# A change to a kernel

A Trainium2 kernel in Tile for eight cores. Each change is traced through the code before it is run; then its result is given, and at the end why.

## The inputs

From the reference program:

~~~python
kernel_name = 'mk_seq_postln_d1_jaxref_r8_a51fd0'
~~~

The reference program's inputs, by name, type and shape, before any split over the cores:

~~~text
L0_attn_x: bfloat16 [4, 1024, 128]
L0_attn_w_aq: bfloat16 [128, 8, 128]
L0_attn_w_ak: bfloat16 [128, 8, 128]
L0_attn_w_av: bfloat16 [128, 8, 128]
L0_attn_w_ao: bfloat16 [8, 128, 128]
L0_ffn_w1_w: bfloat16 [512, 128]
L0_ffn_w1_s: bfloat16 [512]
L0_ffn_w2_w: bfloat16 [512, 128]
L0_ffn_w2_s: bfloat16 [512]
L0_ffn_h1_w: bfloat16 [512, 512]
L0_ffn_h1_s: bfloat16 [512]
L0_ffn_h2_w: bfloat16 [512, 512]
L0_ffn_h2_s: bfloat16 [512]
L0_ffn_w3_w: bfloat16 [128, 512]
L0_ffn_w3_s: bfloat16 [128]
~~~

## The kernel

This version passes the check below.

~~~python
import numpy as np
import ml_dtypes
from contextlib import ExitStack
import concourse.bass as bass
from concourse import mybir
from concourse.libnrt import (
    PhysicalAddress,
    get_dma_mask_from_physical,
    logical_to_physical_core_id,
)
F32 = mybir.dt.float32
BF16 = mybir.dt.bfloat16
ACT = mybir.ActivationFunctionType
ALU = mybir.AluOpType
ENG = mybir.EngineType
NH = 4
T = 1024
EPS = 1e-5
ALL = ("core_a", "core_b", "hbm")
CHUNKS = {"W": (0, 4), "U": (4, 2), "V": (6, 2)}
def input_shard_spec():
    spec = {
        "L0_attn_x": (("core_a", "core_b"), None, None),
        "L0_attn_w_aq": (None, "hbm", None),
        "L0_attn_w_ak": (None, "hbm", None),
        "L0_attn_w_av": (None, "hbm", None),
        "L0_attn_w_ao": ("hbm", None, None),
    }
    for n in ("w1", "w2", "h1", "h2", "w3"):
        spec[f"L0_ffn_{n}_w"] = (ALL, None)
        spec[f"L0_ffn_{n}_s"] = (ALL,)
    return spec
def _tables():
    pos = np.arange(T, dtype=np.float64)
    freq = np.power(10000.0, -np.arange(64, dtype=np.float64) / 64)
    ang = freq[:, None] * pos[None, :]
    cos = np.cos(ang)
    sin = np.sin(ang)
    tab = np.zeros((128, 2, 2, 512), np.float64)
    for half in range(2):
        for row in (0, 64):
            tab[row : row + 64, half, 0] = cos[:, half * 512 : half * 512 + 512]
            tab[row : row + 64, half, 1] = sin[:, half * 512 : half * 512 + 512]
    pair = np.zeros((128, 2, 128))
    for r in range(8):
        for a in range(16):
            pair[r * 16 + a, 0, (r // 2) * 16 + a] = 1
            pair[r * 16 + a, 1, 64 + (r // 2) * 16 + a] = 1
    small = np.concatenate([np.eye(128), pair.reshape(128, 256)], axis=1)
    bf = ml_dtypes.bfloat16
    return np.ascontiguousarray(tab.reshape(128, 2048)).astype(bf), small.astype(bf)
def _score_tiles(q0, nq):
    tiles = []
    cur, width = [], 0
    off = [(J, max(0, J + 1 - q0)) for J in range(q0 + nq - 1)]
    for J, i0 in sorted(off, key=lambda p: p[1]):
        w = (nq - i0) * 128
        for t in tiles:
            if t[1] + w <= 512:
                t[0].append((J, i0, nq - i0, t[1]))
                t[1] += w
                break
        else:
            tiles.append([[(J, i0, nq - i0, 0)], w])
    diag = [(q0 + i, i, 1, i * 128) for i in range(nq)]
    if nq * 128 + tiles[-1][1] <= 512:
        short = tiles.pop()
        tiles.append([diag + [(J, i0, n, c + nq * 128) for J, i0, n, c in short[0]], nq * 128 + short[1]])
    else:
        tiles.append([diag, nq * 128])
    return tiles[-1:] + tiles[:-1]
def kernel(tc, ins, outs):
    nc = tc.nc
    out = outs[0]
    x = ins["L0_attn_x"]
    tab_np, small_np = _tables()
    tab_d = nc.inline_tensor(tab_np, name="rope_tab")
    small_d = nc.inline_tensor(small_np, name="small_tab")
    V, G = nc.vector, nc.gpsimd
    es = ExitStack()
    with es:
        const = es.enter_context(tc.tile_pool(name="const", bufs=1))
        work = es.enter_context(tc.tile_pool(name="work", bufs=2))
        dram = es.enter_context(tc.tile_pool(name="dram", bufs=1, space=bass.MemoryType.DRAM))
        ps_s = es.enter_context(tc.tile_pool(name="ps_s", bufs=2, space=bass.MemoryType.PSUM))
        ps_r = es.enter_context(tc.tile_pool(name="ps_r", bufs=4, space=bass.MemoryType.PSUM))
        rx, snd, fin, gat = {}, {}, {}, {}
        for c, (q0, nq) in CHUNKS.items():
            rx[c] = const.tile([128, nq, 128], BF16, name=f"rx{c}")
            snd[c] = const.tile([128, nq, 128], BF16, name=f"snd{c}")
        for g in range(2):
            fin[g] = const.tile([128, 2, 128], BF16, name=f"fin{g}")
            gat[g] = dram.tile([4, 512, 128], BF16, name=f"gat{g}")
        wmine = const.tile([128, 704], BF16, name="wmine")
        wall = const.tile([128, 8, 704], BF16, name="wall")
        cc = es.enter_context(
            tc.collective(
                replica_groups=[list(range(8))],
                shared_outs=[*(t[:] for t in rx.values()), *(t[:] for t in gat.values()), wall[:]],
                sems=6,
            )
        )
        sem_rx = dict(zip("WUV", cc.sems[0:3]))
        sem_gat = cc.sems[3:5]
        sem_w = cc.sems[5]
        small = const.tile([128, 384], BF16, name="small")
        tab = const.tile([128, 2, 2, 512], BF16, name="tab")
        xn = const.tile([128, 8, 128], BF16, name="xn")
        wq = const.tile([128, 512], BF16, name="wq")
        wk = const.tile([128, 512], BF16, name="wk")
        wv = const.tile([128, 512], BF16, name="wv")
        wo = const.tile([128, 4, 128], BF16, name="wo")
        w12 = const.tile([128, 128], BF16, name="w12")
        h12 = const.tile([128, 512], BF16, name="h12")
        w3n = const.tile([16, 512], BF16, name="w3n")
        s12 = const.tile([128, 1], BF16, name="s12")
        sh12 = const.tile([128, 1], BF16, name="sh12")
        s3 = const.tile([16, 1], BF16, name="s3")
        ident = small[:, 0:128]
        xr = x[0].rearrange("(k p) m -> p k m", p=128)
        col = lambda n: ins[f"L0_ffn_{n}_s"][:].rearrange("(p o) -> p o", o=1)
        nc.sync.dma_start(out=xn[:, 0:4], in_=xr[:, 0:4])
        nc.scalar.dma_start(out=wk[:], in_=ins["L0_attn_w_ak"][:].rearrange("m h d -> m (h d)"))
        nc.sync.dma_start(out=small[:, 0:128], in_=small_d[:, 0:128])
        nc.scalar.dma_start(out=wq[:], in_=ins["L0_attn_w_aq"][:].rearrange("m h d -> m (h d)"))
        nc.sync.dma_start(out=tab[:, 0], in_=tab_d[:, 0:1024])
        nc.sync.dma_start(out=wv[:], in_=ins["L0_attn_w_av"][:].rearrange("m h d -> m (h d)"))
        nc.sync.dma_start(out=wo[:], in_=ins["L0_attn_w_ao"][:].rearrange("h d m -> d h m"))
        nc.sync.dma_start(out=xn[:, 4:8], in_=xr[:, 4:8])
        nc.sync.dma_start(out=tab[:, 1], in_=tab_d[:, 1024:2048])
        nc.sync.dma_start(out=h12[0:64], in_=ins["L0_ffn_h1_w"][:])
        nc.sync.dma_start(out=h12[64:128], in_=ins["L0_ffn_h2_w"][:])
        nc.sync.dma_start(out=w12[0:64], in_=ins["L0_ffn_w1_w"][:])
        nc.sync.dma_start(out=w12[64:128], in_=ins["L0_ffn_w2_w"][:])
        nc.sync.dma_start(out=w3n[:], in_=ins["L0_ffn_w3_w"][:])
        nc.sync.dma_start(out=small[:, 128:384], in_=small_d[:, 128:384])
        warm = const.tile([128, 512], BF16, name="warm")
        V.memset(warm[:], 0.0)
        warm_f = const.tile([128, 1], F32, name="warm_f")
        nc.scalar.activation(out=warm_f[:], in_=warm[:, 0:1], func=ACT.Exp)
        mhalf = const.tile([128, 2, 1], F32, name="mhalf")
        G.memset(mhalf[:], -0.5)
        vp = const.tile([128, 8, 4, 130], BF16, name="vp")
        G.memset(vp[:, :, :, 128:130], 1.0)
        with nc.allow_non_contiguous_dma(reason="small scale vectors"):
            G.dma_start(out=s12[0:64], in_=col("w1"))
            G.dma_start(out=s12[64:128], in_=col("w2"))
            G.dma_start(out=sh12[0:64], in_=col("h1"))
            G.dma_start(out=sh12[64:128], in_=col("h2"))
            G.dma_start(out=s3[:], in_=col("w3"))
        def warmup(n):
            pt = ps_s.tile([128, 1024], F32, name="pwarm", tag="s")
            for _ in range(n):
                nc.tensor.matmul(pt[:, 0:512], lhsT=warm[:, 0:128], rhs=warm[:], start=True, stop=True)
        xT = const.tile([128, 1024], BF16, name="xT")
        rot = {
            kind: [const.tile([128, 2, 1024], BF16, name=f"{kind}r{p}") for p in range(2)] for kind in "qk"
        }
        weo = {kind: const.tile([128, 2, 2, 2, 64], BF16, name=f"weo{kind}") for kind in "kq"}
        for kind, raw in (("k", wk), ("q", wq)):
            w5 = raw[:].rearrange("m (p hh eo d) -> m p eo hh d", p=2, hh=2, eo=2)
            for p in range(2):
                V.tensor_copy(weo[kind][:, p], w5[:, p])
        wvT = const.tile([128, 512], BF16, name="wvT")
        wvo = const.tile([128, 512], BF16, name="wvo")
        def evac(eng, out, in_):
            if eng is V:
                V.tensor_copy(out, in_)
            else:
                nc.scalar.copy(out=out, in_=in_)
        def xpose(hf, eng):
            pt = ps_r.tile([128, 512], BF16, name="pt", tag="r")
            for k in range(4):
                nc.tensor.transpose(pt[:, k * 128 : k * 128 + 128], xn[:, hf * 4 + k, :], ident)
            evac(eng, xT[:, hf * 512 : hf * 512 + 512], pt[:])
        def rope(kind, p, hf, eng=None, eng2=None):
            rhs = xT[:, hf * 512 : hf * 512 + 512]
            ab = work.tile([128, 2, 512], BF16, name="ab", bufs=3)
            t = work.tile([128, 2, 2, 512], BF16, name="ropet", bufs=3)
            def part(eo):
                def go():
                    pr = ps_r.tile([128, 512], F32, name="pr", tag="r")
                    nc.tensor.matmul(
                        pr[:], lhsT=weo[kind][:, p, eo].rearrange("m a d -> m (a d)"), rhs=rhs, start=True, stop=True
                    )
                    evac(eng if eo == 0 else eng2, ab[:, eo, :], pr[:])
                    V.tensor_tensor(
                        out=t[:, eo],
                        in0=ab[:, eo, :].rearrange("p (o n) -> p o n", o=1).to_broadcast([128, 2, 512]),
                        in1=tab[:, hf],
                        op=ALU.mult,
                    )
                    if eo == 1:
                        dst = rot[kind][p]
                        c = slice(hf * 512, hf * 512 + 512)
                        V.tensor_tensor(out=dst[:, 0, c], in0=t[:, 0, 0], in1=t[:, 1, 1], op=ALU.subtract)
                        G.tensor_tensor(out=dst[:, 1, c], in0=t[:, 1, 0], in1=t[:, 0, 1], op=ALU.add)
                return go
            return [part(0), part(1)]
        def vprep():
            pt = ps_r.tile([128, 512], BF16, name="pt", tag="r")
            for h in range(4):
                nc.tensor.transpose(pt[:, h * 128 : h * 128 + 128], wv[:, h * 128 : h * 128 + 128], ident)
            nc.scalar.copy(out=wvT[:], in_=pt[:])
        def vprep2():
            pw = ps_r.tile([128, 512], F32, name="pw", tag="r")
            for h in range(4):
                nc.tensor.matmul(
                    pw[:, h * 128 : h * 128 + 128], lhsT=wvT[:, h * 128 : h * 128 + 128], rhs=wo[:, h, :], start=True, stop=True
                )
            nc.scalar.copy(out=wvo[:], in_=pw[:])
        def vproj(k, eng=None):
            def go():
                pv_ = ps_r.tile([128, 512], F32, name="pvp", tag="r")
                nc.tensor.matmul(pv_[:], lhsT=xT[:, k * 128 : k * 128 + 128], rhs=wvo[:], start=True, stop=True)
                evac(eng, vp[:, k, :, 0:128], pv_[:].rearrange("p (h d) -> p h d", h=4))
            return go
        w12s = const.tile([128, 128], BF16, name="w12s")
        h12s = const.tile([128, 512], BF16, name="h12s")
        w3s = const.tile([16, 512], BF16, name="w3s")
        def wscale():
            V.tensor_scalar(out=w12s[:], in0=w12[:], scalar1=s12[:], scalar2=None, op0=ALU.mult)
            for dst, src, sc in ((h12s, h12, sh12), (w3s, w3n, s3)):
                V.tensor_scalar(
                    out=dst[:].rearrange("p (k R j) -> p k R j", k=4, R=8),
                    in0=src[:].rearrange("p (R k j) -> p k R j", k=4, R=8),
                    scalar1=sc[:],
                    scalar2=None,
                    op0=ALU.mult,
                )
        def wpose():
            pt = ps_r.tile([128, 704], BF16, name="ptw", tag="r")
            nc.tensor.transpose(pt[:, 0:128], w12s[:], ident)
            for k in range(4):
                nc.tensor.transpose(pt[:, 128 + k * 128 : 256 + k * 128], h12s[:, k * 128 : k * 128 + 128], ident)
            for k in range(4):
                nc.tensor.transpose(pt[:, 640 + k * 16 : 656 + k * 16], w3s[:, k * 128 : k * 128 + 128], small[0:16, 0:16])
            V.tensor_copy(wmine[:].rearrange("p (j n) -> p n j", j=16), pt[:].rearrange("p (n j) -> p n j", j=16))
            inc = cc.remote_dma_broadcast_einops(wall[:], wmine[:], remote_sem=sem_w, repeat="R p n -> S p R n")
            cc.wait_inc(sem_w, inc, acquire=[wall[:]])
        wallv = wall[:].rearrange("p R (j n) -> p n (R j)", j=16)
        def w_l1(which, c):
            return wallv[:, which * 4 + c, :]
        def w_h(which, k, c):
            return wallv[:, 8 + k * 8 + which * 4 + c, :]
        def w_o(k):
            return wallv[:, 40 + k, :]
        acc = {c: const.tile([128, nq, 128], F32, name=f"acc{c}") for c, (q0, nq) in CHUNKS.items()}
        def attn(c, p):
            q0, nq = CHUNKS[c]
            tiles = _score_tiles(q0, nq)
            P = work.tile([128, 4, 2, 512], BF16, name="P", bufs=2)
            qr, kr = rot["q"][p], rot["k"][p]
            where = {}
            spieces = []
            for n, (items, width) in enumerate(tiles):
                for J, i0, ni, o in items:
                    for i in range(ni):
                        where[J, i0 + i] = (n, o + i * 128)
                def score(n=n, items=items, width=width):
                    ps = ps_s.tile([128, 2, 512], F32, name="ps", tag="s")
                    for J, i0, ni, o in items:
                        for eo in range(2):
                            for hh in range(2):
                                rows = slice(hh * 64, hh * 64 + 64)
                                qc = (q0 + i0) * 128
                                nc.tensor.matmul(
                                    ps[:, hh, o : o + ni * 128],
                                    lhsT=kr[rows, eo, J * 128 : J * 128 + 128],
                                    rhs=qr[rows, eo, qc : qc + ni * 128],
                                    start=(eo == 0),
                                    stop=(eo == 1),
                                )
                    nc.scalar.activation(
                        out=P[:, n, :, 0:width], in_=ps[:, :, 0:width], func=ACT.Exp, scale=1.0 / 128
                    )
                    if n == 0:
                        dg = P[:, n, :, 0 : nq * 128].rearrange("p h (b i) -> p h b i", i=128)
                        G.affine_select(
                            out=dg,
                            in_=dg,
                            pattern=[[0, 2], [0, nq], [1, 128]],
                            compare_op=ALU.is_ge,
                            fill=0.0,
                            base=0,
                            channel_multiplier=-1,
                        )
                spieces.append(score)
            def pvpart(hh, i0):
                def go():
                    pv = ps_r.tile([128, 2, 256], F32, name="pv", tag="r")
                    h = 2 * p + hh
                    for s in range(2):
                        last = q0 + i0 + s
                        for J in range(last + 1):
                            n, o = where[J, i0 + s]
                            nc.tensor.matmul(
                                pv[:, s, 0:129],
                                lhsT=P[:, n, hh, o : o + 128],
                                rhs=vp[:, J, h, 0:129],
                                start=(J == 0),
                                stop=(J == last),
                            )
                    rinv = work.tile([128, 2, 1], F32, name="rinv")
                    V.reciprocal(rinv[:], pv[:, :, 128:129])
                    tmp = work.tile([128, 2, 128], F32, name="tmp", bufs=3)
                    V.tensor_tensor(
                        out=tmp[:], in0=pv[:, :, 0:128], in1=rinv[:].to_broadcast([128, 2, 128]), op=ALU.mult
                    )
                    ac = acc[c][:, i0 : i0 + 2, :]
                    if h == 0:
                        V.scalar_tensor_tensor(
                            out=ac, in0=xn[:, q0 + i0 : q0 + i0 + 2, :], scalar=0.5, in1=tmp[:], op0=ALU.mult, op1=ALU.add
                        )
                    elif h == 3:
                        V.tensor_tensor(out=snd[c][:, i0 : i0 + 2, :], in0=ac, in1=tmp[:], op=ALU.add)
                    else:
                        G.tensor_tensor(out=ac, in0=ac, in1=tmp[:], op=ALU.add)
                return go
            return spieces, [pvpart(hh, i0) for hh in range(2) for i0 in range(0, nq, 2)]
        def a2a(c):
            inc = cc.remote_dma_broadcast_einops(
                rx[c][:], snd[c][:], remote_sem=sem_rx[c], rearrange="R (S a) k m -> S (R a) k m"
            )
            cc.wait_inc(sem_rx[c], inc, acquire=[rx[c][:]])
        def layernorm(src, dst, nt):
            st = work.tile([128, 2, 6], F32, name="st")
            mv = work.tile([128, 2, 2], F32, name="mv")
            for t in range(nt):
                V.bn_stats(out=st[:, t, :], in_=src[:, t, :])
                V.bn_aggr(out=mv[:, t, :], in_=st[:, t, :])
            ve = work.tile([128, 2, 1], F32, name="ve")
            V.tensor_scalar(out=ve[:, 0:nt], in0=mv[:, 0:nt, 1:2], scalar1=EPS, scalar2=None, op0=ALU.add)
            rstd = work.tile([128, 2, 1], F32, name="rstd")
            G.tensor_tensor(out=rstd[:, 0:nt], in0=ve[:, 0:nt], in1=mhalf[:, 0:nt], op=ALU.pow)
            for t in range(nt):
                V.tensor_scalar(
                    out=dst[:, t, :], in0=src[:, t, :], scalar1=mv[:, t, 0:1], scalar2=rstd[:, t, :], op0=ALU.subtract, op1=ALU.mult
                )
        def ffn(c):
            q0, nq = CHUNKS[c]
            nt = nq // 2
            N = nt * 128
            S = {}
            def f_in():
                p1 = ps_r.tile([128, nt, 128], F32, name="p1", tag="r")
                rv = rx[c][:].rearrange("p (t o) m -> p t o m", o=2)
                for o in range(2):
                    nc.tensor.matmul(
                        p1[:], lhsT=small[:, 128 + o * 128 : 256 + o * 128], rhs=rv[:, :, o, :], start=(o == 0), stop=(o == 1)
                    )
                S["y"] = work.tile([128, nt, 128], BF16, name=f"y{c}")
                layernorm(p1, S["y"], nt)
            def f_t():
                pt = ps_r.tile([128, N], BF16, name="pt", tag="r")
                for t in range(nt):
                    nc.tensor.transpose(pt[:, t * 128 : t * 128 + 128], S["y"][:, t, :], ident)
                S["yT"] = work.tile([128, N], BF16, name=f"yT{c}")
                V.tensor_copy(S["yT"][:], pt[:])
                S["h"] = work.tile([128, 4, N], BF16, name=f"h0{c}")
            kk = 4 // nt
            parts = 2 if c == "V" else 1
            step = kk // parts
            def f_l1(k0):
                def go():
                    ab = ps_s.tile([128, 2, kk, N], F32, name="pab", tag="s")
                    for h in range(parts):
                        for which in range(2):
                            for k in range(h * step, h * step + step):
                                nc.tensor.matmul(
                                    ab[:, which, k, :], lhsT=w_l1(which, k0 + k), rhs=S["yT"][:], start=True, stop=True
                                )
                    for h in range(parts):
                        ks = slice(h * step, h * step + step)
                        th = work.tile([128, step, N], F32, name=f"th{step}")
                        nc.scalar.activation(out=th[:], in_=ab[:, 0, ks], func=ACT.Tanh, scale=0.5)
                        V.scalar_tensor_tensor(out=th[:], in0=th[:], scalar=1.0, in1=ab[:, 0, ks], op0=ALU.add, op1=ALU.mult)
                        V.scalar_tensor_tensor(
                            out=S["h"][:, k0 + h * step : k0 + h * step + step, :],
                            in0=th[:],
                            scalar=0.5,
                            in1=ab[:, 1, ks],
                            op0=ALU.mult,
                            op1=ALU.mult,
                        )
                return go
            def f_h(which):
                def go():
                    ph = ps_s.tile([128, 4, N], F32, name="ph", tag="s")
                    hn = work.tile([128, 4, N], BF16, name=f"h{which + 1}{c}")
                    w = 4 // parts
                    def first(o, k):
                        return k == 0 and (parts == 1 or o == 0)
                    def end(o, k):
                        return k == 3 and (parts == 1 or o == 3)
                    for kh in range(parts):
                        for o in range(4):
                            for k in range(kh * w, kh * w + w):
                                nc.tensor.matmul(
                                    ph[:, o, :], lhsT=w_h(which, k, o), rhs=S["h"][:, k, :], start=first(o, k), stop=end(o, k)
                                )
                    for oh in range(parts):
                        os_ = slice(oh * w, oh * w + w)
                        nc.scalar.activation(out=hn[:, os_], in_=ph[:, os_], func=ACT.Gelu)
                    S["h"] = hn
                return go
            def f_out():
                po = ps_r.tile([128, nt, 128], F32, name="po", tag="r")
                for t in range(nt):
                    for k in range(4):
                        nc.tensor.matmul(
                            po[:, t, :], lhsT=S["h"][:, k, t * 128 : t * 128 + 128], rhs=w_o(k), start=(k == 0), stop=(k == 3)
                        )
                z = work.tile([128, nt, 128], F32, name=f"z{c}")
                V.tensor_tensor(out=z[:], in0=po[:], in1=S["y"][:], op=ALU.add)
                if c == "W":
                    layernorm(z, fin[0], nt)
                    gather(0)
                else:
                    layernorm(z, fin[1][:, "UV".index(c) : "UV".index(c) + 1, :], 1)
                    if c == "V":
                        gather(1)
            return [f_in, f_t, *[f_l1(k0) for k0 in range(0, 4, kk)], f_h(0), f_h(1), f_out]
        def gather(g):
            sem = sem_gat[g]
            for arm in tc.SwitchCoreId([ENG.Pool, ENG.SP]):
                r = arm.logical % 8
                dst_phys = logical_to_physical_core_id(arm.logical - r, arm.node_id_4, trn_type="TRN2")
                pa = PhysicalAddress.from_phys(dst_phys, node_id=arm.node_id_4)
                mask = get_dma_mask_from_physical(arm.pa.phys, dst_phys)
                dv = gat[g][:].rearrange("b (t o c a) m -> c o b a t m", t=2, o=2, c=8, a=16)[r]
                cc.remote_dma(
                    dv, fin[g][:], remote_sem=sem, pid=pa.pnc, routing_id=pa.rid, dma_engine_mask=mask
                )
                if r == 0:
                    total = 0
                    for rr in range(8):
                        sp = logical_to_physical_core_id(arm.logical + rr, arm.node_id_4, trn_type="TRN2")
                        total += bin(get_dma_mask_from_physical(sp, dst_phys)).count("1")
                    cc.wait_inc(sem, total, acquire=[gat[g][:]])
                    ov = out[:, g * 512 : g * 512 + 512, :].rearrange("b (s r) m -> s b (r m)", s=16)
                    iv = gat[g][:].rearrange("b (s r) m -> s b (r m)", s=16)
                    nc.sync.dma_start(out=ov, in_=iv)
        def run(*fs):
            for f in fs:
                f()
        warmup(6)
        xpose(0, None)
        ropes = {(k, p, hf): rope(k, p, hf, None, V if p else None) for hf in range(2) for p in range(2) for k in "kq"}
        (sw0, pw0), (sw1, pw1) = attn("W", 0), attn("W", 1)
        (su0, pu0), (su1, pu1) = attn("U", 0), attn("U", 1)
        (sv0, pv0), (sv1, pv1) = attn("V", 0), attn("V", 1)
        fw, fu, fv = ffn("W"), ffn("U"), ffn("V")
        vps = [vproj(k, (None, V)[k in (5, 7)]) for k in range(8)]
        R = ropes
        run(*R["k", 0, 0], *R["q", 0, 0])
        xpose(1, None)
        vprep()
        run(*R["k", 0, 1])
        vprep2()
        run(R["q", 0, 1][0], sw0[0], R["q", 0, 1][1], vps[0], sw0[1], vps[1], sw0[2], vps[2], vps[3])
        run(R["k", 1, 0][0], su0[0], pw0[0], R["k", 1, 0][1], vps[4], su0[1], pw0[1], R["q", 1, 0][0], su0[2])
        run(R["q", 1, 0][1], vps[5], pw0[2], pw0[3], sw1[0], pu0[0], R["k", 1, 1][0], sw1[1], pu0[1], R["k", 1, 1][1])
        run(sw1[2], sv0[0], vps[6], pw1[0], R["q", 1, 1][0], sv0[1], pw1[1], R["q", 1, 1][1], vps[7], pw1[2], sv0[2], pw1[3])
        a2a("W")
        run(sv0[3], pv0[0], su1[0], wscale, wpose, su1[1], pv0[1], su1[2])
        with tc.manual_schedule(engines={ENG.PE}):
            run(sv1[0], pu1[0], fw[0], sv1[1], pu1[1])
            a2a("U")
            run(sv1[2], fw[1], fw[2], sv1[3], fw[3], pv1[0], fu[0])
            with tc.high_priority():
                run(pv1[1])
                a2a("V")
            run(fw[4], fu[1], fu[2])
            with tc.high_priority():
                fv[0]()
            run(fw[5])
            with tc.high_priority():
                run(*fv[1:3])
            run(fu[3], fw[6], fu[4])
            with tc.high_priority():
                run(fv[3])
            run(fu[5])
            with tc.high_priority():
                run(*fv[4:6])
~~~

## The check

Each version is built for the chip and then run in the instruction-level simulator with its race detector on. The run must end, and the outputs must be finite and agree with the reference within bounds. A version can fail by a data race, a semaphore race, a deadlock, NaN or inf, wrong values, a read of memory that it has not written, or a refusal by the build. The simulator fills memory that was never written with NaN and refuses most reads of bytes that still belong to an earlier tile. Tile gives a tile its slot at its first write; tiles of one tag take their slots in the order in which the code first writes them, while other ready work may be reordered; a deadlock over slots is found when the kernel is built. The race detector takes semaphore waits and drains, with what follows from them, as order. Queue order serves between TensorE's matmuls and transposes, except in the row-tile case below; on another engine it does not order a compute instruction's write after an earlier compute instruction's read, whatever the distance. It also counts as data races, when nothing orders them, two engines on one PSUM bank and 32-partition quadrant, reads included; two matmuls from different row tiles of one tiling mode into one bank and quadrant; and two Pool instructions in which different Q7 cores both read or both write the same 16 partitions, the cores being counted from each operand's start partition. A wait on an engine's compute instruction covers its earlier compute instructions. Most reads of SBUF or PSUM bytes last written under another tensor's name are refused, padding included.

## Change 1, to the kernel above

~~~diff
--- before.py
+++ after.py
@@ -173,7 +173,7 @@
             for k in range(4):
                 nc.tensor.transpose(pt[:, k * 128 : k * 128 + 128], xn[:, hf * 4 + k, :], ident)
             evac(eng, xT[:, hf * 512 : hf * 512 + 512], pt[:])
-        def rope(kind, p, hf, eng=None, eng2=None):
+        def rope(kind, p, hf, eng=None, eng2=None, add=G):
             rhs = xT[:, hf * 512 : hf * 512 + 512]
             ab = work.tile([128, 2, 512], BF16, name="ab", bufs=3)
             t = work.tile([128, 2, 2, 512], BF16, name="ropet", bufs=3)
@@ -194,7 +194,7 @@
                         dst = rot[kind][p]
                         c = slice(hf * 512, hf * 512 + 512)
                         V.tensor_tensor(out=dst[:, 0, c], in0=t[:, 0, 0], in1=t[:, 1, 1], op=ALU.subtract)
-                        G.tensor_tensor(out=dst[:, 1, c], in0=t[:, 1, 0], in1=t[:, 0, 1], op=ALU.add)
+                        add.tensor_tensor(out=dst[:, 1, c], in0=t[:, 1, 0], in1=t[:, 0, 1], op=ALU.add)
                 return go
             return [part(0), part(1)]
         def vprep():
@@ -249,7 +249,7 @@
         def attn(c, p):
             q0, nq = CHUNKS[c]
             tiles = _score_tiles(q0, nq)
-            P = work.tile([128, 4, 2, 512], BF16, name="P", bufs=2)
+            P = work.tile([128, 4, 2, 512], BF16, name="P", bufs=4)
             qr, kr = rot["q"][p], rot["k"][p]
             where = {}
             spieces = []
@@ -315,7 +315,7 @@
                     elif h == 3:
                         V.tensor_tensor(out=snd[c][:, i0 : i0 + 2, :], in0=ac, in1=tmp[:], op=ALU.add)
                     else:
-                        G.tensor_tensor(out=ac, in0=ac, in1=tmp[:], op=ALU.add)
+                        (V if c == "V" and h == 2 else G).tensor_tensor(out=ac, in0=ac, in1=tmp[:], op=ALU.add)
                 return go
             return spieces, [pvpart(hh, i0) for hh in range(2) for i0 in range(0, nq, 2)]
         def a2a(c):
@@ -444,30 +444,35 @@
         def run(*fs):
             for f in fs:
                 f()
-        warmup(6)
-        xpose(0, None)
-        ropes = {(k, p, hf): rope(k, p, hf, None, V if p else None) for hf in range(2) for p in range(2) for k in "kq"}
-        (sw0, pw0), (sw1, pw1) = attn("W", 0), attn("W", 1)
-        (su0, pu0), (su1, pu1) = attn("U", 0), attn("U", 1)
-        (sv0, pv0), (sv1, pv1) = attn("V", 0), attn("V", 1)
-        fw, fu, fv = ffn("W"), ffn("U"), ffn("V")
-        vps = [vproj(k, (None, V)[k in (5, 7)]) for k in range(8)]
-        R = ropes
-        run(*R["k", 0, 0], *R["q", 0, 0])
-        xpose(1, None)
-        vprep()
-        run(*R["k", 0, 1])
-        vprep2()
-        run(R["q", 0, 1][0], sw0[0], R["q", 0, 1][1], vps[0], sw0[1], vps[1], sw0[2], vps[2], vps[3])
-        run(R["k", 1, 0][0], su0[0], pw0[0], R["k", 1, 0][1], vps[4], su0[1], pw0[1], R["q", 1, 0][0], su0[2])
-        run(R["q", 1, 0][1], vps[5], pw0[2], pw0[3], sw1[0], pu0[0], R["k", 1, 1][0], sw1[1], pu0[1], R["k", 1, 1][1])
-        run(sw1[2], sv0[0], vps[6], pw1[0], R["q", 1, 1][0], sv0[1], pw1[1], R["q", 1, 1][1], vps[7], pw1[2], sv0[2], pw1[3])
-        a2a("W")
-        run(sv0[3], pv0[0], su1[0], wscale, wpose, su1[1], pv0[1], su1[2])
         with tc.manual_schedule(engines={ENG.PE}):
-            run(sv1[0], pu1[0], fw[0], sv1[1], pu1[1])
+            R = {
+                (k, p, hf): rope(k, p, hf, None, V if p and k == "k" else None, G if k == "k" or p else V)
+                for hf in range(2)
+                for p in range(2)
+                for k in "kq"
+            }
+            (sw0, pw0), (sw1, pw1) = attn("W", 0), attn("W", 1)
+            (su0, pu0), (su1, pu1) = attn("U", 0), attn("U", 1)
+            (sv0, pv0), (sv1, pv1) = attn("V", 0), attn("V", 1)
+            fw, fu, fv = ffn("W"), ffn("U"), ffn("V")
+            vps = [vproj(k, (None, V)[k in (0, 1)]) for k in range(8)]
+            warmup(7)
+            xpose(0, None)
+            run(*R["k", 0, 0], *R["q", 0, 0])
+            xpose(1, None)
+            vprep()
+            run(*R["k", 0, 1])
+            vprep2()
+            run(sw0[0], *R["q", 0, 1], sw0[1], sw0[2], vps[0], vps[1], vps[2], vps[3])
+            run(su0[0], pw0[0], R["k", 1, 0][0], su0[1], pw0[1], R["k", 1, 0][1], pw0[2], su0[2], R["q", 1, 0][0])
+            run(pw0[3], sv0[0], R["q", 1, 0][1], vps[4], vps[5], pu0[0], sv0[1], R["k", 1, 1][0], pu0[1])
+            run(sw1[0], R["k", 1, 1][1], vps[6], sw1[1], R["q", 1, 1][0], sw1[2], vps[7], pw1[0], pw1[1])
+            run(sv0[2], R["q", 1, 1][1], pw1[2], pw1[3], sv0[3])
+            a2a("W")
+            wscale()
+            run(su1[0], pv0[0], su1[1], wpose, pv0[1], su1[2], sv1[0], pu1[0], fw[0], sv1[1], pu1[1])
             a2a("U")
-            run(sv1[2], fw[1], fw[2], sv1[3], fw[3], pv1[0], fu[0])
+            run(sv1[2], fw[1], sv1[3], fw[2], pv1[0], fw[3], fu[0])
             with tc.high_priority():
                 run(pv1[1])
                 a2a("V")
~~~

### Trace

1. Hunks in order.
- `rope` gains `add=G`; the sum into `dst[:, 1, c]` runs on `add`, so VectorE or Pool. It touches `rot` and tag `ropet`.
- Tag `P` goes from 2 to 4 slots of 4·2·512·2 = 8192 B.
- The `acc` add for chunk V, h = 2 moves from Pool to VectorE.
- The main sequence moves inside `tc.manual_schedule(engines={ENG.PE})`. Warmup becomes 7, the rope, vproj and score pieces are reordered, `wscale` and `wpose` shift, and the evacuation engines of ropes and vproj change. It touches tags `s`, `r`, `P`, `ab`, `ropet`, `tmp` and `rinv`, and the order around `a2a("W")`.
- In the later run `fw[2]` and `fw[3]` move relative to `sv1[3]` and `pv1[0]`.

2. `add.tensor_tensor(out=dst[:, 1, c], in0=t[:, 1, 0], in1=t[:, 0, 1], op=ALU.add)`. The expression `G if k == "k" or p else V` gives VectorE only for q with p = 0, on both halves. Both inputs are bf16 in SBUF and start at partition 0, so two inputs from different quadrants do not occur. `t[:, 1, 0]` is written at eo = 1 and `t[:, 0, 1]` at eo = 0, both by VectorE multiplies. Is the VectorE read after the VectorE write ordered? The Trainium skill's VectorE page says the pipeline drain alone does not make such a read safe. Here every operand is a pool tile, for which Tile records the dependency and generates the semaphore; the neighbouring subtract already has the same form. Closed.

3. The `acc` add for V, h = 2: `ac` is an F32 slice of `acc["V"]` and `tmp` is F32, both in SBUF. The update is in place with identical patterns, and `tensor_tensor` has no mode that splits one tensor over two ports. The h = 1 writer is Pool (`pv0[1]`), a tracked cross-engine dependency. The h = 3 reader is VectorE in `pv1[1]`. The operands are legal.

4. SBUF space. `const` comes to about 68 KiB: `rot` 16 KiB, `wall` 11 KiB, `vp` 8.1 KiB, `rx`/`snd` 4 KiB, `acc` 4 KiB, `tab` 4 KiB, the rest small. `work` has P 32 KiB, `ropet` 12 KiB, `ab` 6 KiB, the h tiles about 24 KiB, `th` 8 KiB and a few more. The sum is near 160 KiB, against about 208 KiB usable. It fits with a wide margin.

5. P slots. Are more than four P tiles open at once? First writes in code order are W0 (`sw0[0]`), U0 (`su0[0]`), V0 (`sv0[0]`), W1 (`sw1[0]`), U1 (`su1[0]`), V1 (`sv1[0]`). U1 is the fifth and needs W0's slot; W0's last read is in `pw0[3]`, ahead of `sv0[0]`. V1 is the sixth and needs U0's slot; its last read is in `pu0[1]`, ahead of `sw1[0]`. No PE instruction waits for a release that its own fixed order puts later.

6. Score tiles by hand.
- W: off-diagonal widths 384, 256 and 128 pack to 512 and 256. The diagonal is 512 wide and stands alone, so 3 tiles.
- U: four widths of 256 and one of 128 pack to 512, 512 and 128. The last merges with the 256 diagonal, so 3 tiles.
- V: six of 256 and one of 128 give three 512s plus 128 merged with the diagonal, so 4 tiles, equal to P's dimension of 4.

The indices `sw[0..2]`, `su[0..2]` and `sv[0..3]` all exist and each runs once per p.

7. Are the scores' operands written first? `sw0` reads q and k blocks 0 to 3, which lie wholly in half 0, so its move ahead of `R["q", 0, 1]` is harmless. `su0` and `sv0` need `k,0,1` and `q,0,1`, both complete by then. `sw1[0]` needs `k,1,0` and `q,1,0`; `R["q", 1, 0][1]` is in the preceding run. `su1[0]` needs `k,1,1`, finished after `sw1[0]`, and `q,1,1`, whose part 1 runs with `sv0[2]`. Every read has its writer earlier.

8. Are the PV operands written first? `pw0[0]` follows `sw0[0..2]` and `vps[0..3]`. `pu0[0]` needs vp blocks up to 5; `vps[4], vps[5]` stand just before it, and `su0[2]` a run earlier. `pw1[0]` follows `sw1[2]`. `pv0[0]` needs vp 6 and 7 and `sv0[3]`; all three precede. `pu1[0]` follows `su1[2]`, and `pv1[0]` follows `sv1[3]`. Column 128 of `vp` comes from the Pool memset to 1.0.

9. The `acc` chain for W: `pw0[0..1]` write it, `pw0[2..3]` and `pw1[0..1]` add to it, and `pw1[2..3]` write `snd["W"]`. All stand before `a2a("W")`. U closes with `pu1[1]` before `a2a("U")`, and V with `pv1[1]` before `a2a("V")`.

10. PSUM slots under a fixed PE order. `ps_s` has 2 slots of 2 banks and `ps_r` has 4 of 1, so 8 banks in all. All tiles of tags `s` and `r` are first written by PE in code order. Could a consumer depend on later PE work? Each `ps` is released by its exp, each `pr` and `pvp` by its copy, and each `pv` by its VectorE reads. Those need only `tmp`, `rinv`, `ab`, `t` or P slots, whose holders are released by earlier code. At most one rope is open between its parts, against 3 slots of `ab` and `ropet`. No slot cycle forms.

11. Bank conflicts. Score matmuls use row tiles 0 and 64, with `ps[:, hh, ...]` at 2048 B per hh, so each row tile has its own bank. Reuse of the slot keeps hh on the same bank and follows the ACT read. The seventh warmup matmul uses the whole array on the first slot. `vps[0]` and `vps[1]` now evacuate through VectorE; the tile has a bank to itself, and the sole reader follows the tracked matmul.

12. Collectives. The order stays `a2a("W")`, weight broadcast, `a2a("U")`, `a2a("V")`, `gather(0)`, `gather(1)`. Each has its own semaphore and one `wait_inc` with the same increment as before. Could a core wait before its own send? Each send is coded before its wait, and no send of W depends on a received value. `fw[0]` reads `rx["W"]` after its acquire, and `fw[2]` reads `wall` after `wpose`. How the builder places the wait on an engine is not printed.

13. FFN order: `fw[1]`, `fw[2]`, `fw[3]`, `fw[4]` stays increasing, and `fu[0]` follows `a2a("U")`. `S["h"]` is created in `fw[1]` before `fw[2]` writes it. `wscale` precedes `wpose`, and `small[:, 128:384]` is loaded at the start. The arithmetic is unchanged apart from the engine of two adds, so the values hold.

14. Weighing. No step leaves a fault. The riskiest new thing is the whole front part under a fixed PE order with P slots shared by six tiles. It is closed by `pw0[3]` standing ahead of `sv0[0]` and `pu0[1]` ahead of `sw1[0]`, so each reused slot is free by code order. The remaining doubt is the unprinted placement of the remote waits. The forecast is a pass.

Verdict before the run: it passes the check (chance of passing: 87 in 100).

### Result

The version passed the check.

## Why change 1 passed

A near version read memory that it had not written, or went out of bounds:

~~~text
concourse.bass_interp.WorkerFailure: Worker process crashed during simulation: 1 (exit code 1), 2 (exit code 1), 3 (exit code 1), 4 (exit code 1), 5 (exit code 1), 6 (exit code 1), 7 (exit code 1), 8 (exit code 1)
Worker 1 raised RuntimeError: Attempt to read data for sbuf tensor vp_157 (id: 32) accessed memory that's partially uninitialized
(The other workers' errors are in this exception's `raised`, and on stderr.)
~~~

From that version to this one:

~~~diff
--- before.py
+++ after.py
@@ -250,5 +250,5 @@
             q0, nq = CHUNKS[c]
             tiles = _score_tiles(q0, nq)
-            P = work.tile([128, 4, 2, 512], BF16, name="P", bufs=2)
+            P = work.tile([128, 4, 2, 512], BF16, name="P", bufs=4)
             qr, kr = rot["q"][p], rot["k"][p]
             where = {}
@@ -466,5 +466,5 @@
             run(sw0[0], *R["q", 0, 1], sw0[1], sw0[2], vps[0], vps[1], vps[2], vps[3])
             run(su0[0], pw0[0], R["k", 1, 0][0], su0[1], pw0[1], R["k", 1, 0][1], pw0[2], su0[2], R["q", 1, 0][0])
-            run(pw0[3], sv0[0], R["q", 1, 0][1], vps[4], pu0[0], sv0[1], vps[5], R["k", 1, 1][0], pu0[1])
+            run(pw0[3], sv0[0], R["q", 1, 0][1], vps[4], vps[5], pu0[0], sv0[1], R["k", 1, 1][0], pu0[1])
             run(sw1[0], R["k", 1, 1][1], vps[6], sw1[1], R["q", 1, 1][0], sw1[2], vps[7], pw1[0], pw1[1])
             run(sv0[2], R["q", 1, 1][1], pw1[2], pw1[3], sv0[3])
~~~

The rule comes from the code and the message: every `vp` block a PV matmul reads must be written by an earlier `vproj` in code order. Tile records the dependency on a write already traced; a write coded later cannot feed an earlier read.

The easiest place to break this is `pu0[0]`. Chunk U has `(4, 2)`, so with `i0 = 0` the loop gives `last = 4` and `5`, and `for J in range(last + 1)` reads `vp` blocks 0 to 5. The passing order `vps[4], vps[5], pu0[0]` writes both missing blocks first.

The near version has `vps[4], pu0[0], sv0[1], vps[5]`. Block 5 then held only columns 128 and 129, from `G.memset(vp[:, :, :, 128:130], 1.0)`, while the matmul reads `0:129`. That matches "partially uninitialized" for `vp_157`. The message names the tensor but not the reading instruction; by code order `pu0[0]` is the only PV part that precedes a block it reads; all other PV parts follow their blocks.

The near diff also changes P from 2 to 4 slots. That does not touch who writes `vp`, and the near version reached simulation, so its two slots did not stop the build. Neither edit was run alone. The kernel before the change also ran `vps[5]` before `pu0[0]`.

On a chip. No chip run of this version is shown, and a pass in the simulator leaves that open.

The trace in hindsight. The forecast was right. Step 8 decided it: it names blocks up to 5 as the need of `pu0[0]` and finds `vps[4], vps[5]` just before it, exactly the order the near version broke. Step 14 ranked the shared P slots as the riskiest new thing, while the near fault lay in the `vp` order that step 8 closed. Steps 12 and 14 left open how the remote waits are placed; `wait_inc` by default executes nothing and later accesses of the acquired buffers wait, and the pass agrees. The pass also settles the slot question of steps 5 and 10 for this order.

To carry over. When projection pieces and their consumers are reordered in a Tile kernel, expand the consumer's loop to its last block index and check that each block's writer stands earlier in code. A memset of a few columns does not count as writing the block.
